# A change to a kernel

A Trainium2 kernel in raw Bass for eight cores. Each change is traced through the code before it is run; then its result is given, and at the end why.

## The inputs

The reference program's inputs, by name, type and shape, before any split over the cores:

~~~text
x: float32 [32, 128, 128]
ctx_1024: float32 [32, 77, 128]
g_xattn: float32 [2]
g_ffn: float32 [2]
L0_xattn_Wq: float32 [128, 128]
L0_xattn_Wkv: float32 [128, 256]
L0_xattn_Wo: float32 [128, 128]
L0_xattn_bo: float32 [128]
L0_ffn_W_enc: float32 [128, 256]
L0_ffn_b_enc: float32 [256]
L0_ffn_W_s2c: float32 [256, 64]
L0_ffn_b_s2c: float32 [64]
L0_ffn_Wr: float32 [64, 8]
L0_ffn_br: float32 [8]
L0_ffn_W1: float32 [8, 64, 128]
L0_ffn_b1: float32 [8, 128]
L0_ffn_W2: float32 [8, 128, 64]
L0_ffn_b2: float32 [8, 64]
L0_ffn_W_c2s: float32 [64, 256]
L0_ffn_b_c2s: float32 [256]
L0_ffn_W_dec: float32 [256, 128]
L0_ffn_b_dec: float32 [128]
L0_ffn_ln_g: float32 [128]
L0_ffn_ln_b: float32 [128]
L1_xattn_Wq: float32 [128, 128]
L1_xattn_bq: float32 [128]
L1_xattn_Wk: float32 [128, 128]
L1_xattn_bk: float32 [128]
L1_xattn_Wv: float32 [128, 128]
L1_xattn_bv: float32 [128]
L1_ffn_Wg: float32 [8, 128]
L1_ffn_routing_bias: float32 [8]
L1_ffn_W1: float32 [8, 341, 128]
L1_ffn_W2: float32 [8, 341, 128]
L1_ffn_W3: float32 [8, 128, 341]
L1_ffn_Ws1: float32 [341, 128]
L1_ffn_Ws2: float32 [341, 128]
L1_ffn_Ws3: float32 [128, 341]
~~~

## The kernel

This version passes the check below. Parts that the changes do not touch are left out, as marked.

~~~python
from contextlib import ExitStack
import numpy as np
import concourse.bass as bass
from concourse import mybir
CORES = 8
BATCHES, T, S, D = 32, 128, 77, 128
B = BATCHES // CORES
NB = 2
G = B // NB
GT = NB * T
AT, AS = B * T, B * S
HEADS = 16
HD = D // HEADS
NQ = 4
QUADS = HEADS // NQ
QR = NQ * HD
# ... lines 17 to 46 left out
RING = 8
PARTS = 4
W3_ORDER = (PARTS - 1, *range(PARTS - 1))
SMALL = [("ws", at[0], at[1], to) for at, to in (
    ((0, 512), 0), ((512, 1024), 512), ((WS["c2s"][0], NS_COLS), WK["c2s"][0]))]
PIECES = SMALL + [(w, i * W1C // PARTS, (i + 1) * W1C // PARTS, i * W1C // PARTS) for w, order in (
    ("w1", range(PARTS)), ("w2", range(PARTS)), ("w3", W3_ORDER)) for i in order]
PIECE = max(b - a for _, a, b, _ in PIECES)
class Signal:
    def __init__(self, sem, per):
        self.sem, self.per = sem, per
    def upto(self, g, k=None):
        return g * self.per + (self.per if k is None else k)
class Norm:
    def __init__(self, signal, sb, name, groups, n, tile, *stages):
        self.n, self.tile = n, tile
# ... lines 63 to 69 stand in the diff
    def mean(self, g, t):
        return self.mv[:, g * self.n + t, 0:1]
    def inverse(self, g, t):
        return self.work[:, 2, g * self.n + t:g * self.n + t + 1]
    def vector_stat(self, nc, g, t):
        nc.vector.bn_stats(self.stats[:, g * self.n + t, :], self.tile(g, t)).then_inc(self.steps.sem, 1)
    def vector_moment(self, nc, dve, g, t):
        dve.wait_ge(self.steps.sem, self.steps.upto(g, t + 1))
        nc.vector.bn_aggr(self.mv[:, g * self.n + t, :], self.stats[:, g * self.n + t, :]).then_inc(self.steps.sem, 1)
    def vector_moments(self, nc, dve, g):
        for t in range(self.n):
            self.vector_stat(nc, g, t)
        for t in range(self.n):
            self.vector_moment(nc, dve, g, t)
    def pool_inverse(self, nc, pool, g, exponent):
        v, y = (self.work[:, k, g * self.n:(g + 1) * self.n] for k in (0, 2))
        pool.wait_ge(self.steps.sem, self.steps.upto(g, 2 * self.n))
        nc.gpsimd.tensor_scalar(v, self.mv[:, g * self.n:(g + 1) * self.n, 1], 1.0, EPS, ALU.mult, ALU.add)\
# ... lines 88 to 93 stand in the diff
            nc.vector.tensor_scalar(out[:, t, :], self.tile(g, t), self.mean(g, t), self.inverse(g, t),
                                    ALU.subtract, ALU.mult).then_inc(self.rows.sem, 1)
    def tensor_turn(self, nc, pe, g, bank, rows, ident):
        for t in range(self.n):
            pe.wait_ge(self.rows.sem, self.rows.upto(g, t + 1))
            last = nc.tensor.transpose(bank[:, t * D:(t + 1) * D], rows[:, t, :], ident)
        last.then_inc(self.turned.sem, 1)
    def scalar_full(self, nc, act, g, bank, out):
        act.wait_ge(self.turned.sem, self.turned.upto(g))
        nc.scalar.copy(out, bank[:, 0:self.n * T]).then_inc(self.full.sem, 1)
    def scalar_high(self, nc, act, g, bank, high):
        act.wait_ge(self.turned.sem, self.turned.upto(g))
        nc.scalar.copy(high, bank[:, 0:self.n * T]).then_inc(self.high.sem, 1)
    def vector_low(self, nc, dve, g, bank, high, low):
        dve.wait_ge(self.high.sem, self.high.upto(g))
        nc.vector.tensor_tensor(low, bank[:, 0:self.n * T], high.bitcast(F32), ALU.subtract).then_inc(self.low.sem, 1)
# ... lines 110 to 112 left out
def unfold_step(nc, dve, unfold, made, g, step, t, v):
# ... lines 114 to 118 left out
    if step == "halve":
        last = nc.vector.tensor_scalar(v, t, -0.5, 0.5, ALU.mult, ALU.add)
# ... lines 121 to 124 left out
    else:
        last = nc.vector.tensor_tensor(t, t, t, ALU.mult)
    last.then_inc(unfold.sem, 1)
class Router:
    def __init__(self, signal, sb, name, k, tri, ident, extra, by_tanh):
# ... lines 130 to 143 left out
        self.steps = signal(f"{name}_steps", 9)
# ... lines 145 to 148 left out
        self.turned = signal(f"{name}_turned", 1)
# ... lines 150 to 152 left out
    def vector_logits(self, nc, dve, g, bank, bias):
        if g:
            dve.wait_ge(self.steps.sem, self.steps.upto(g - 1))
            dve.wait_ge(self.ranks.sem, self.ranks.upto(g - 1))
        nc.vector.tensor_tensor(self.lg[:, :, :], bank[:, 0:NB * E0].rearrange("p (t e) -> p t e", e=E0),
                                bias.rearrange("p (o e) -> p o e", o=1).to_broadcast([T, NB, E0]), ALU.add)\
            .then_inc(self.logits.sem, 1)
    def vector_shift(self, nc, dve, g):
        own = self.lg.rearrange("p t (e o) -> p t e o", o=1).to_broadcast([T, NB, E0, E0])
        other = self.lg.rearrange("p t (o e) -> p t o e", o=1).to_broadcast([T, NB, E0, E0])
        dve.wait_ge(self.logits.sem, self.logits.upto(g))
        nc.vector.tensor_reduce(self.top[:, :], self.lg[:, :, :], AX.X, ALU.max).then_inc(self.steps.sem, 1)
        nc.vector.tensor_tensor(self.eq[:, :, :, :], other, own, ALU.is_equal).then_inc(self.compared.sem, 1)
        nc.vector.tensor_tensor(self.gr[:, :, :, :], other, own, ALU.is_gt).then_inc(self.compared.sem, 1)
        dve.wait_ge(self.steps.sem, self.steps.upto(g, 1))
        nc.vector.tensor_tensor(self.d[:, :, :], self.lg[:, :, :], self.wide(self.top), ALU.subtract)\
            .then_inc(self.steps.sem, 1)
    def scalar_exp(self, nc, act, g):
        act.wait_ge(self.steps.sem, self.steps.upto(g, 2))
        if self.by_tanh:
            nc.scalar.activation(self.ex[:, :, :], self.d[:, :, :], ACT.Tanh, scale=TANH_SCALE).then_inc(self.exp.sem, 1)
# ... lines 174 to 178 left out
    def vector_step(self, nc, dve, g, i):
        if i in UNFOLD_STEPS:
            unfold_step(nc, dve, self.unfold, self.exp, g, i, self.ex[:, :, :], self.d[:, :, :])
        elif i == 0:
# ... lines 183 to 185 left out
            nc.vector.tensor_tensor(eq, eq, tri, ALU.mult).then_inc(self.ranks.sem, 1)
# ... lines 187 to 190 left out
        elif i == 2:
            dve.wait_ge(self.ranks.sem, self.ranks.upto(g))
            nc.vector.tensor_reduce(self.rank[:, :, :], self.gr[:, :, :, :], AX.X, ALU.add).then_inc(self.steps.sem, 1)
        elif i == 3:
            dve.wait_ge(self.steps.sem, self.steps.upto(g, 3))
# ... lines 196 to 199 left out
            nc.vector.scalar_tensor_tensor(out=self.em[:, :, :], in0=self.rank[:, :, :], scalar=self.k - 0.5,
                                           in1=self.ex[:, :, :], op0=ALU.is_lt, op1=ALU.mult).then_inc(self.steps.sem, 1)
        elif i == 4:
            dve.wait_ge(self.steps.sem, self.steps.upto(g, 4))
            nc.vector.tensor_reduce(self.tot[:, :], self.em[:, :, :], AX.X, ALU.add).then_inc(self.steps.sem, 1)
        elif i == 5:
            dve.wait_ge(self.steps.sem, self.steps.upto(g, 5))
            nc.vector.reciprocal(self.tot[:, :], self.tot[:, :]).then_inc(self.steps.sem, 1)
        elif i == 6:
            dve.wait_ge(self.steps.sem, self.steps.upto(g, 6))
            if g:
                dve.wait_ge(self.turned.sem, self.turned.upto(g - 1))
            nc.vector.tensor_tensor(self.d[:, :, :], self.em[:, :, :], self.wide(self.tot), ALU.mult)\
                .then_inc(self.steps.sem, 1)
            nc.vector.tensor_tensor(self.parts[:, :, 0:E0].bitcast(F32R), self.em[:, :, :], self.wide(self.tot), ALU.mult)\
                .then_inc(self.steps.sem, 1)
        else:
            n = self.n
            dve.wait_ge(self.steps.sem, self.steps.upto(g, 8))
            nc.vector.tensor_tensor(self.parts[:, :, n:n + E0].bitcast(F32R), self.d[:, :, :], self.parts[:, :, 0:E0],
                                    ALU.subtract).then_inc(self.steps.sem, 1)
    def tensor_turn(self, nc, pe, g, bank):
        pe.wait_ge(self.steps.sem, self.steps.upto(g))
        for t in range(NB):
            last = nc.tensor.transpose(bank[:, t * T:(t + 1) * T], self.parts[:, t, :], self.ident)
        last.then_inc(self.turned.sem, 1)
    def scalar_keep(self, nc, act, g, bank, out):
        act.wait_ge(self.turned.sem, self.turned.upto(g))
# ... lines 228 to 237 left out
def build(nc, x_d, ctxt_d, gates_d, wa_d, rows_d, const_d, ws_d, wf_d, wl_d, sel0_d, sel1_d, w1_d, w2_d, w3_d, out_d):
    with ExitStack() as ctx:
        def sb(name, shape, dt=F32):
            return ctx.enter_context(nc.sbuf_tensor(name, shape, dt))
        def signal(name, per=1):
            return Signal(ctx.enter_context(nc.semaphore(name)), per)
# ... lines 244 to 264 left out
        def wcol(name, i=0, n=None, rows=128):
            a, b = WF[name]
            return wf[0:rows, a:b] if n is None else wf[0:rows, a + i * n:a + (i + 1) * n]
# ... lines 268 to 282 left out
        zeroed = signal("zeroed")
        exponent_set = signal("exponent_set")
        sel0_zeroed, parts_zeroed, sel1_zeroed, rows_zeroed = (
            signal("sel0_zeroed"), signal("parts_zeroed", 2), signal("sel1_zeroed"), signal("rows_zeroed", 2))
        idle_ready = signal("idle_ready")
        half_b = sb("half_b", [128, 4])
        gl = sb("gl", [128, 2, D])
        f_xn = sb("f_xn", [T, G, NB, D])
        f_xt = sb("f_xt", [D, G, GT])
        te, tm = sb("te", [128, 2, GT]), sb("tm", [128, 2, GT])
        half_w = sb("half_w", [128, 2 * 2 * M0 + 2 * D])
        ones = sb("ones", [128, 128])
        idle = sb("idle", [128, 512], BF16)
        c_bias, dec_row = sb("c_bias", [128, 1]), sb("dec_row", [128, D])
        c32 = sb("c32", [128, GT])
        cs = sb("cs", [128, G, GT], F32R)
# ... lines 299 to 305 stand in the diff
        halves, gl_ready = signal("halves", 2), signal("gl_ready")
        bias_made, bias_ready = signal("bias_made"), signal("bias_ready", 2)
        enc_made, enc_tanh = signal("enc_made"), signal("enc_tanh", 2)
        c_made, c_full, c_high, c_ready, l_made = (signal(n) for n in ("c_made", "c_full", "c_high", "c_ready", "l_made"))
        z_made, g_made, r_ready, hp_ready, y_made = (
            signal(n, E0) for n in ("z_made", "g_made", "r_ready", "hp_ready", "y_made"))
        ys_high, ys_ready, m_made, d_made = (signal(n) for n in ("ys_high", "ys_ready", "m_made", "d_made"))
        m_tanh, dn_ready, f_bias, f_done = signal("m_tanh", 2), signal("dn_ready", NB), signal("f_bias"), signal("f_done", NB)
        bqs, bvt = sb("bqs", [128, 1]), sb("bvt", [128, D])
        kt, v1 = sb("kt", [D, AS]), sb("v1", [S, AT])
# ... lines 316 to 322 stand in the diff
        small_ready = signal("small_ready", 4)
        k1_made, k1_ready, v1_made, v1_ready = (signal(n) for n in ("k1_made", "k1_ready", "v1_made", "v1_ready"))
        q1_made, q1_ready, s_made, s_top, ss1_ready, ex1_ready, ex1_tanh = (
            signal(n) for n in ("q1_made", "q1_ready", "s_made", "s_top", "ss1_ready", "ex1_ready", "ex1_tanh"))
        ex1_halved, ex1_inverse, ex1_unfold = (signal(n) for n in ("ex1_halved", "ex1_inverse", "ex1_unfold"))
        tot_steps, p_turned, pt_ready, o_made, a_bias = (
            signal("tot_steps", 3), signal("p_turned"), signal("pt_ready"), signal("o_made"), signal("a_bias"))
        a_done, l1_made = signal("a_done", NB), signal("l1_made")
        h1_made, h2_made, gate_made, si_ready, ab_ready, ag_ready, ah_ready, al_ready, down_made = (
            signal(n, CH) for n in ("h1_made", "h2_made", "gate_made", "si_ready", "ab_ready", "ag_ready", "ah_ready",
                                    "al_ready", "down_made"))
        al_last = signal("al_last")
        od_ready, od_turned, x_out, stored = signal("od_ready"), signal("od_turned"), signal("x_out"), signal("stored", 16)
        a0_norm = Norm(signal, sb, "a0_norm", 1, B, lambda g, t: x[:, t, :], "rows")
        x_turned, xt_ready = signal("x_turned"), signal("xt_ready")
        k_made, kcs, kf_ready, kb_ready = signal("k_made", 2), signal("kcs", 2), signal("kf_ready"), signal("kb_ready", NQ - 1)
# ... lines 339 to 366 left out
        with ExitStack() as l1:
# ... lines 368 to 372 left out
            a_xn, b_xn = sb1("a_xn", [T, NB, D]), sb1("b_xn", [T, NB, D])
# ... lines 374 to 417 left out
        with nc.Block() as block:
            @block.sync
            def _(sp_):
# ... lines 421 to 440 left out
                for g in range(G):
# ... lines 442 to 444 left out
                sp_.wait_ge(stored.sem, 16 * G)
            @block.gpsimd
            def _(pool):
# ... lines 448 to 457 left out
                def ffn_bias(g):
                    pool.wait_ge(gl_ready.sem, 1)
                    pool.wait_ge(f_norm.rows.sem, f_norm.rows.upto(g))
                    nc.gpsimd.tensor_tensor(xh_of(g), xh_of(g), gl[:, 1:2, :].to_broadcast([T, NB, D]), ALU.add)\
                        .then_inc(f_bias.sem, 1)
                def attention_bias(g):
                    pool.wait_ge(small_ready.sem, 4)
                    pool.wait_ge(a_norm.rows.sem, a_norm.rows.upto(g))
# ... lines 466 to 480 left out
                nc.gpsimd.memset(sel0[:, :].bitcast(F32), 0.0).then_inc(sel0_zeroed.sem, 1)
                nc.gpsimd.memset(router0.parts[:, :, :], 0.0).then_inc(parts_zeroed.sem, 1)
                nc.gpsimd.memset(router1.parts[:, :, :], 0.0).then_inc(parts_zeroed.sem, 1)
                pool.wait_ge(sel0_zeroed.sem, 1)
                nc.gpsimd.dma_start(sel0[0:2 * E0, :], sel0_d.bitcast(F32R)).then_inc(sel0_in.sem, 16)
                pool.wait_ge(zeroed.sem, 3)
                nc.gpsimd.memset(vx[:, :, :, HD:HD + 1], 1.0).then_inc(zeroed.sem, 1)
                pool.wait_ge(exponent_set.sem, 1)
                a0_norm.pool_inverse(nc, pool, 0, exponent)
                pool.wait_ge(zeroed.sem, 4)
                pool.wait_ge(v_part.sem, 2)
                nc.gpsimd.tensor_tensor(vx_parts[:, :, :, 2, 0:HD], vr1.rearrange(heads, b=B, h=HEADS),
                                        vx_parts[:, :, :, 1, 0:HD], ALU.subtract).then_inc(v_third.sem, 1)
                pool.wait_ge(v_third.sem, 1)
                for u in range(UNITS):
# ... lines 496 to 504 stand in the diff
                        nc.gpsimd.memset(sel1[:, :].bitcast(F32), 0.0).then_inc(sel1_zeroed.sem, 1)
                ffn_bias(0)
                after_attention0(pool)
                pool.wait_ge(sel1_zeroed.sem, 1)
                nc.gpsimd.dma_start(sel1[0:2 * (E1 + 1), :], sel1_d.bitcast(F32R)).then_inc(sel1_in.sem, 16)
                piece_low_(small)
                ffn_bias(1)
                for i in range(small + 1, small + 3):
                    piece_low_(i)
# ... lines 514 to 519 stand in the diff
                b_norm.pool_inverse(nc, pool, 0, exponent)
                d_norm.pool_inverse(nc, pool, 1, exponent)
                for i in range(after_w2 - 2, after_w2 + 2):
                    piece_low_(i)
                for n in range(G * CH - LAST):
# ... lines 525 to 530 stand in the diff
                        piece_low_(after_w2 + 2)
                    if n == 8:
                        piece_low_(after_w2 + 3)
                    if n == 5:
                        attention_bias(1)
            @block.scalar
            def _(act):
                def exps(u):
                    act.wait_ge(t_full.sem, u + 1)
                    if u >= 2:
                        act.wait_ge(p2_ready.sem, u - 1)
                    nc.scalar.activation(p32[:, u % 2, :], bank_t[u % 2][0:S, :], ACT.Exp)
                    if u >= 4:
                        act.wait_ge(pv_done.sem, u - 3)
                    nc.scalar.activation(p1[:, u % 4, :], bank_t[u % 2][0:S, :], ACT.Exp).then_inc(p1_ready.sem, 1)
                def turned(b):
                    act.wait_ge(on_turned.sem, b + 1)
                    nc.scalar.copy(ot[:, b % 2, :], bank_w[:, 0:T]).then_inc(ot_ready.sem, 1)
# ... lines 549 to 554 stand in the diff
                    act.wait_ge(enc_made.sem, g + 1)
                    if g == 0:
                        act.wait_ge(halves.sem, 2)
                    if g:
                        act.wait_ge(c_made.sem, g)
                    for i in range(2):
                        nc.scalar.activation(te[:, i, :], bank_f[g][:, i * GT:(i + 1) * GT], ACT.Tanh,
                                             bias=half_b[:, i:i + 1], scale=0.5).then_inc(enc_tanh.sem, 1)
                def front_input(g):
                    act.wait_ge(c_made.sem, g + 1)
                    if g == 0:
                        act.wait_ge(bias_ready.sem, 2)
                    if g:
                        act.wait_ge(l_made.sem, g)
                        act.wait_ge(c_ready.sem, g)
                    nc.scalar.activation(c32[:, :], bank_f[g][:, 0:GT], ACT.Identity, bias=c_bias[:, :])\
                        .then_inc(c_full.sem, 1)
                    nc.scalar.activation(cs[:, g, :], bank_f[g][:, 0:GT], ACT.Identity, bias=c_bias[:, :])\
# ... lines 573 to 575 left out
                def relu(n):
# ... lines 577 to 579 left out
                    nc.scalar.activation(r[:, n % 2, :], bank_z[n % 2][:, 0:GT], ACT.Relu, bias=wcol("b1", n % E0, 1))\
# ... lines 581 to 586 left out
                def tail_tanh(g):
# ... lines 588 to 590 left out
                    for i in range(2):
                        nc.scalar.activation(tm[:, i, :], bank_c[:, i * GT:(i + 1) * GT], ACT.Tanh,
                                             bias=half_b[:, 2 + i:3 + i], scale=0.5).then_inc(m_tanh.sem, 1)
                def a_turned_rows(g):
                    if g:
                        act.wait_ge(q1_made.sem, g)
                    a_norm.scalar_full(nc, act, g, bank_p, a_xt[:, :])
                def a_queries(g):
# ... lines 599 to 603 left out
                    nc.scalar.activation(qt[:, :], bank_p[:, 0:GT], ACT.Identity, bias=bqs[:, :], scale=D ** -0.5)\
                        .then_inc(q1_ready.sem, 1)
                def a_exps(g):
# ... lines 607 to 610 left out
                    if g:
                        nc.scalar.activation(ex1[:, :, :], ss1[:, :, :], ACT.Tanh, scale=TANH_SCALE)\
# ... lines 613 to 649 left out
                for j in range(NQ - 1):
                    nc.scalar.activation(kb[:, j, :, :], kf.rearrange("d (b s) -> d b s", b=B), ACT.Copy,
                                         scale=cc("mask")[:, j:j + 1]).then_inc(kb_ready.sem, 1)
# ... lines 653 to 656 left out
                act.wait_ge(v_rest.sem, 1)
                nc.scalar.copy(vx_parts[:, :, :, 1, 0:HD], vr1.rearrange(heads, b=B, h=HEADS)).then_inc(v_part.sem, 1)
                for u in range(UNITS):
                    exps(u)
                    if u == 0:
                        queries_turned(1)
                    if u == 2:
                        act.wait_ge(small_in.sem, 32)
                        nc.scalar.activation(tg[:, :], g_raw[:, :], ACT.Tanh).then_inc(gate_tanh.sem, 1)
                        act.wait_ge(wf_in.sem, 16)
                        nc.scalar.mul(half_w[:, :], wf[:, WF["s2c"][0]:WF["dec"][1]], 0.5).then_inc(halves.sem, 1)
                        nc.scalar.mul(half_b[:, :], wf[:, WF["b_enc"][0]:WF["b_c2s"][1]], 0.5).then_inc(halves.sem, 1)
                    if u in (2 * QUADS - 1, 3 * QUADS - 1):
                        turned(u // QUADS - 1)
                    if u == 6:
                        act.wait_ge(bias_made.sem, 1)
# ... lines 673 to 678 stand in the diff
                piece_high_(0)
                front_input(0)
                piece_high_(1)
                turned(B - 1)
                act.wait_ge(k1_made.sem, 1)
                nc.scalar.activation(kt[:, :], bank_s[0][:, 0:AS], ACT.Identity, bias=lcol("bk")).then_inc(k1_ready.sem, 1)
                piece_high_(2)
                nc.scalar.mul(gl.rearrange("p a d -> p (a d)"), wf[:, WF["ln_g"][0]:WF["ln_b"][1]], tg[:, 2:3])\
                    .then_inc(gl_ready.sem, 1)
                act.wait_ge(v1_made.sem, 1)
                nc.scalar.copy(v1[:, :], bank_s[1][0:S, :]).then_inc(v1_ready.sem, 1)
                router0.scalar_exp(nc, act, 0)
                piece_high_(small)
# ... lines 692 to 697 stand in the diff
                for e in range(2, E0):
                    relu(e)
                    if e == 4:
                        front_input(1)
                    if e in (3, 6):
                        piece_high_(small + e // 3)
                tail_high(0)
                router0.scalar_exp(nc, act, 1)
                piece_high_(small + 3)
                tail_tanh(0)
                relu(E0)
                front_keep(1)
# ... lines 710 to 715 stand in the diff
                a_queries(0)
                tail_high(1)
                a_exps(0)
                a_turned(0)
                tail_tanh(1)
                for i in range(small + 6, after_w2 + 2):
                    piece_high_(i)
                nc.scalar.activation(table[:, :], tg[:, 0:1], ACT.Silu)
                b_high(0)
                router1.scalar_exp(nc, act, 0)
                for n in range(G * CH):
                    silu(n)
                    if n == 9:
                        a_exps(1)
                    if n == 21:
                        router1.scalar_exp(nc, act, 1)
                    if n >= 2:
                        chunk_high(n - 2)
                    if n == 2:
                        piece_high_(after_w2 + 2)
                    if n == 5:
# ... lines 737 to 742 stand in the diff
                        a_queries(1)
                    if n == 11:
                        a_turned(1)
                    if n == 18:
                        b_high(1)
                    if n == CH:
                        b_keep(1)
                    if n == CH + DOWN_LAG:
                        output(0)
                chunk_high(G * CH - 2)
                chunk_high(G * CH - 1)
                output(1)
            @block.vector
            def _(dve):
                def rotate(made, n, table, out, of, batches, done):
                    dve.wait_ge(made.sem, n)
                    out = out.rearrange("d (b t) -> d b t", b=batches)
                    nc.vector.tensor_tensor(
                        out, of.rearrange("d (b t) -> d b t", b=batches),
                        cc(table).rearrange("d (o t) -> d o t", o=1).to_broadcast(list(out.shape)), ALU.mult)\
# ... lines 763 to 768 left out
                def shift(u):
# ... lines 770 to 777 left out
                    parts = bank_o[b % 2][:, 0:HEADS * VP].rearrange("t (h n c) -> t h c n", h=HEADS, n=3)
                    nc.vector.tensor_reduce(sums(), parts, AX.X, ALU.add).then_inc(o_sum.sem, 1)
                def output_inverse(b):
                    dve.wait_ge(o_sum.sem, b + 1)
                    nc.vector.reciprocal(rec[:, b % 2, :], sums()[:, :, HD]).then_inc(o_rec.sem, 1)
                def output_divide(b):
                    dve.wait_ge(o_rec.sem, b + 1)
                    if b >= 2:
                        dve.wait_ge(on_turned.sem, b - 1)
                    nc.vector.tensor_tensor(on[:, b % 2, :, :], sums()[:, :, 0:HD],
                                            rec[:, b % 2, :].rearrange("t (h o) -> t h o", o=1)
                                            .to_broadcast([T, HEADS, HD]), ALU.mult).then_inc(on_ready.sem, 1)
                def residual0(b):
                    dve.wait_ge(w_done.sem, b + 1)
                    nc.vector.scalar_tensor_tensor(out=x[:, b, :], in0=bank_w[:, T:T + D], scalar=tg[:, 0:1],
                                                   in1=x[:, b, :], op0=ALU.mult, op1=ALU.add).then_inc(x_done.sem, 1)
# ... lines 794 to 801 stand in the diff
                    low = cs[M0:128, g, :]
                    nc.vector.tensor_tensor(low, c32[M0:128, :], low.bitcast(F32), ALU.subtract).then_inc(c_ready.sem, 1)
                def front_logits(g):
                    dve.wait_ge(l_made.sem, g + 1)
                    router0.vector_logits(nc, dve, g, bank_f[g], wcol("br"))
                    router0.vector_shift(nc, dve, g)
                def gated0(n):
                    dve.wait_ge(r_ready.sem, n + 1)
                    dve.wait_ge(g_made.sem, n + 1)
                    if n >= 3:
                        dve.wait_ge(y_made.sem, n - 2)
                    nc.vector.tensor_tensor(hp[:, n % 3, :], bank_g[n % 2][:, 0:GT], r[:, n % 2, :], ALU.mult)\
                        .then_inc(hp_ready.sem, 1)
                def tail_low(g):
                    dve.wait_ge(ys_high.sem, g + 1)
                    nc.vector.tensor_tensor(ys[M0:128, :], bank_y[M0:128, 0:GT], ys[M0:128, :].bitcast(F32), ALU.subtract)\
                        .then_inc(ys_ready.sem, 1)
                def tail_centre(g, t):
                    dve.wait_ge(gl_ready.sem, 1)
                    if g:
                        dve.wait_ge(f_done.sem, f_done.upto(g - 1))
                    dve.wait_ge(d_norm.steps.sem, d_norm.steps.upto(g, NB + t + 1))
                    nc.vector.scalar_tensor_tensor(out=dn[:, t, :], in0=bank_dec[g][:, t * D:(t + 1) * D],
                                                   scalar=d_norm.mean(g, t), in1=gl[:, 0, :], op0=ALU.subtract,
                                                   op1=ALU.mult).then_inc(dn_ready.sem, 1)
                def tail_add(g):
                    dve.wait_ge(d_norm.steps.sem, d_norm.steps.upto(g))
                    dve.wait_ge(dn_ready.sem, dn_ready.upto(g))
                    dve.wait_ge(f_bias.sem, g + 1)
                    for t in range(NB):
                        nc.vector.scalar_tensor_tensor(out=x[:, g * NB + t, :], in0=dn[:, t, :],
                                                       scalar=d_norm.inverse(g, t), in1=x[:, g * NB + t, :],
                                                       op0=ALU.mult, op1=ALU.add).then_inc(f_done.sem, 1)
# ... lines 835 to 844 stand in the diff
                    nc.vector.tensor_reduce(top[:, :], scores, AX.X, ALU.max).then_inc(s_top.sem, 1)
                    dve.wait_ge(s_top.sem, g + 1)
                    if g:
                        dve.wait_ge(ex1_ready.sem, g)
                    nc.vector.tensor_tensor(ss1[:, :, :], scores,
                                            top.rearrange("t (b o) -> t b o", o=1).to_broadcast([T, NB, S]),
                                            ALU.subtract).then_inc(ss1_ready.sem, 1)
                def a_halve():
                    dve.wait_ge(ex1_tanh.sem, 1)
                    nc.vector.tensor_scalar(ss1[:, :, :], ex1[:, :, :], -0.5, 0.5, ALU.mult, ALU.add)\
                        .then_inc(ex1_halved.sem, 1)
                def a_invert(t):
                    dve.wait_ge(ex1_halved.sem, 1)
                    nc.vector.reciprocal(ss1[:, t, :], ss1[:, t, :]).then_inc(ex1_inverse.sem, 1)
                def a_unfold():
                    dve.wait_ge(ex1_inverse.sem, NB)
                    nc.vector.tensor_scalar(ex1[:, :, :], ss1[:, :, :], -1.0, None, ALU.add).then_inc(ex1_unfold.sem, 1)
                    for k in range(2):
                        dve.wait_ge(ex1_unfold.sem, k + 1)
                        nc.vector.tensor_tensor(ex1[:, :, :], ex1[:, :, :], ex1[:, :, :], ALU.mult)\
                            .then_inc(ex1_unfold.sem, 1)
                def a_totals(g):
# ... lines 867 to 876 left out
                    nc.vector.tensor_scalar(tot[:, :], tot[:, :], tg[:, 1:2], None, ALU.mult).then_inc(tot_steps.sem, 1)
                def a_residual(g):
# ... lines 879 to 881 left out
                    for t in range(NB):
                        nc.vector.scalar_tensor_tensor(out=x[:, g * NB + t, :], in0=bank_p[:, t * D:(t + 1) * D],
                                                       scalar=tot[:, t:t + 1], in1=x[:, g * NB + t, :], op0=ALU.mult,
# ... lines 885 to 888 left out
                def b_rows(g):
                    if g:
                        dve.wait_ge(b_norm.turned.sem, g)
                    b_norm.vector_rows(nc, dve, g, b_xn[:, :, :])
# ... lines 893 to 898 left out
                def product(n):
# ... lines 900 to 906 left out
                    nc.vector.tensor_tensor(out, bank_h2[n % 2][:, 0:GT], si[:, n % 2, :], ALU.mult)\
                        .then_inc(ab_ready.sem, 1)
                def gated1(n):
# ... lines 910 to 915 left out
                    nc.vector.tensor_tensor(ag[:, n % 3, :], bank_gate[:, 0:GT], ab[:, n % 3, :], ALU.mult)\
                        .then_inc(ag_ready.sem, 1)
                def add_output(g):
                    dve.wait_ge(od_turned.sem, g + 1)
                    nc.vector.scalar_tensor_tensor(out=xh_of(g), in0=bank_p[:, 0:GT].rearrange("t (b d) -> t b d", b=NB),
                                                   scalar=tg[:, 3:4], in1=xh_of(g), op0=ALU.mult, op1=ALU.add)\
                        .then_inc(x_out.sem, 1)
                def rows0(t):
                    nc.vector.tensor_scalar(xn[:, t, :], x[:, t, :], a0_norm.mean(0, t), a0_norm.inverse(0, t),
                                            ALU.subtract, ALU.mult).then_inc(a0_norm.rows.sem, 1)
# ... lines 926 to 928 left out
                def quad_queries(c, g):
                    rows = slice(c * QR, (c + 1) * QR)
                    dve.wait_ge(qcs.sem, 2 * g + 2)
                    nc.vector.tensor_tensor(half(qz[rows, c, :], g), bank_q[g][1][rows, 0:GT], half(qc[rows, :], g), ALU.add)\
# ... lines 933 to 940 left out
                dve.wait_ge(a0_norm.steps.sem, a0_norm.steps.upto(0))
# ... lines 942 to 949 left out
                nc.vector.tensor_scalar(kb[:, NQ - 1, :, :], kf.rearrange("d (b s) -> d b s", b=B),
                                        cc("mask")[:, NQ - 1:NQ], None, ALU.mult).then_inc(kb_last.sem, 1)
# ... lines 952 to 955 left out
                for u in range(UNITS):
                    maximum(u)
                    shift(u)
# ... lines 959 to 973 left out
                        output(u // QUADS - 2)
                    if u in (2 * QUADS + 2, 3 * QUADS + 2):
                        if u // QUADS == 2:
                            dve.wait_ge(gate_tanh.sem, 1)
                        residual0(u // QUADS - 2)
                        if u // QUADS == 3:
                            front_norm(0)
                    if u == 2 * QUADS + 1:
                        dve.wait_ge(wl_in.sem, 16)
                        dve.wait_ge(parts_zeroed.sem, 2)
                        nc.vector.memset(router1.parts[:, :, E1:E1 + 1], 1.0).then_inc(small_ready.sem, 1)
                        nc.vector.memset(router1.parts[:, :, 2 * E1 + 1:2 * E1 + 2], 0.0).then_inc(small_ready.sem, 1)
                        nc.vector.tensor_scalar(bqs[:, :], lcol("bq"), D ** -0.5, None, ALU.mult)\
                            .then_inc(small_ready.sem, 1)
                        dve.wait_ge(gate_tanh.sem, 1)
# ... lines 989 to 995 stand in the diff
                front_logits(0)
# ... lines 997 to 1003 stand in the diff
                    if e == 5:
                        front_input_low(1)
                tail_low(0)
                front_logits(1)
                router0.vector_gates(nc, dve, 1)
                dve.wait_ge(d_made.sem, 1)
                d_norm.vector_moments(nc, dve, 0)
                for t in range(NB):
                    tail_centre(0, t)
                for e in range(E0):
# ... lines 1014 to 1021 stand in the diff
                a_totals(0)
                a_residual(0)
                b_norm_(0)
                dve.wait_ge(d_made.sem, G)
                d_norm.vector_moments(nc, dve, 1)
                b_rows(0)
                for t in range(NB):
                    tail_centre(1, t)
                b_low(0)
                b_logits(0)
                router1.vector_step(nc, dve, 0, router1.plan[0])
                for n in range(G * CH):
                    if 2 <= n < G * CH - 1:
                        gated1(n - 2)
                    if n == 10:
                        a_invert(1)
                    router_steps = router1.plan[slice(*ROUTER_STEPS.get(n, (0, 0)))]
                    for k in router_steps[:1]:
                        router1.vector_step(nc, dve, 1, k)
                    product(n)
                    if n == G * CH - 2:
                        gated1(n - 1)
                    if n == 0:
                        for k in router1.plan[1:6]:
                            router1.vector_step(nc, dve, 0, k)
                        tail_add(1)
                    if n == 1:
                        dve.wait_ge(f_done.sem, f_done.upto(1))
                        for t in range(NB):
                            a_norm.vector_stat(nc, 1, t)
                            router1.vector_step(nc, dve, 0, router1.plan[6 + t])
                        for t in range(NB):
                            a_norm.vector_moment(nc, dve, 1, t)
# ... lines 1055 to 1062 stand in the diff
                        a_halve()
                        a_invert(0)
                    if n == 10:
                        a_unfold()
                    if n == 11:
                        a_totals(1)
                    if n == 12:
                        a_residual(1)
                    if n == 13:
                        b_norm_(1)
                    if n == 17:
                        b_rows(1)
                    if n == 19:
                        b_low(1)
                    if n == 20:
                        b_logits(1)
# ... lines 1079 to 1082 left out
                for n in range(G * CH - LAST, G * CH):
# ... lines 1084 to 1088 left out
            def _(pe):
# ... lines 1090 to 1139 left out
                def front_turn(g):
                    f_norm.tensor_turn(nc, pe, g, bank_f[g], f_xn[:, g, :, :], ident)
                def front_encode(g):
                    pe.wait_ge(f_norm.full.sem, g + 1)
# ... lines 1144 to 1232 left out
                def tail_decode_rows(g):
                    if g == 0:
                        pe.wait_ge(router0.ready.sem, 1)
                    else:
                        pe.wait_ge(hp_ready.sem, G * E0)
# ... lines 1238 to 1248 left out
                def a_turn(g):
# ... lines 1250 to 1253 left out
                    a_norm.tensor_turn(nc, pe, g, bank_p, a_xn, ident)
                def a_queries(g):
                    pe.wait_ge(a_norm.full.sem, g + 1)
# ... lines 1257 to 1267 left out
                def a_turn_weights(g):
# ... lines 1269 to 1272 left out
                    if g == 0:
                        pe.wait_ge(router0.ready.sem, G)
# ... lines 1275 to 1288 left out
                def b_logits(g):
                    pe.wait_ge(b_norm.full.sem, g + 1)
# ... lines 1291 to 1299 left out
                def up(n):
# ... lines 1301 to 1303 left out
                    if n == 0:
                        pe.wait_ge(piece_low.sem, after_w2)
                        pe.wait_ge(r_ready.sem, G * E0)
                        pe.wait_ge(hp_ready.sem, G * E0)
                    if n == 1:
                        pe.wait_ge(dn_ready.sem, dn_ready.upto(G - 1))
# ... lines 1310 to 1313 left out
                    if n >= 2:
                        if n < G * CH - 1:
# ... lines 1316 to 1319 left out
                def spread_gate1(n):
# ... lines 1321 to 1323 left out
                    if c == 0:
                        if g == 0:
                            pe.wait_ge(sel1_in.sem, 16)
                            pe.wait_ge(ys_ready.sem, G)
# ... lines 1328 to 1340 left out
                def last_down(chunks):
                    out = bank_d[G - 1][:, 0:GT]
# ... lines 1343 to 1347 left out
                    for n in chunks:
                        if n >= G * CH - LAST:
                            pe.wait_ge(al_last.sem, n + 1 - (G * CH - LAST))
                        else:
                            pe.wait_ge(al_ready.sem, n + 1)
                        nc.tensor.matmul(out, w_of(w3h, w3l, ORDER[n])[0], al[:, n % 4, :], start=False,
                                         stop=n == G * CH - 1).then_inc(down_made.sem, 1)
                def turn_output(g):
                    pe.wait_ge(od_ready.sem, g + 1)
                    pe.wait_ge(router1.logits.sem, G)
# ... lines 1358 to 1370 left out
                def turn_queries(g):
                    if g:
                        pe.wait_ge(v_rest.sem, 1)
                    for t in range(NB):
                        pe.wait_ge(a0_norm.rows.sem, g * NB + t + 1)
# ... lines 1376 to 1478 left out
                for n in range(G * CH):
                    up(n)
                    if n == G * CH - 2:
# ... lines 1482 to 1506 left out
                down(G * CH - DOWN_LAG)
                last_down(range(G * CH - DOWN_LAG + 1, G * CH))
# ... lines 1509 to 1511 left out
def _constants():
# ... lines 1513 to 1522 left out
    scale = np.float32(HD ** -0.5)
    put("ident", np.eye(128, dtype=np.float32))
    put("cosq", cos * scale)
    put("sinq", sin * scale)
# ... lines 1527 to 1538 left out
def _pack(at, total, parts, rows=128):
    out = np.zeros((rows, total), np.float32)
# ... lines 1541 to 1545 left out
def _weights(i):
# ... lines 1547 to 1550 left out
    rows = lambda v: np.broadcast_to(v.reshape(1, -1), (128, v.size))
# ... lines 1552 to 1556 left out
    wf = _pack(WF, NF_COLS, {
# ... lines 1558 to 1561 left out
        "b_c2s": i["L0_ffn_b_c2s"].reshape(2, 128).T, "br": rows(i["L0_ffn_br"]),
        "ln_g": rows(i["L0_ffn_ln_g"]), "ln_b": rows(i["L0_ffn_ln_b"])})
    wl = _pack(WL, NL_COLS, {
        "q": i["L1_xattn_Wq"].T, "k": i["L1_xattn_Wk"].T, "v": i["L1_xattn_Wv"].T,
        "bq": i["L1_xattn_bq"].reshape(128, 1), "bk": i["L1_xattn_bk"].reshape(128, 1), "bv": rows(i["L1_xattn_bv"]),
        "wg": i["L1_ffn_Wg"].T, "rb": rows(i["L1_ffn_routing_bias"])})
# ... lines 1568 to 1573 left out
    return {
        "gates": np.broadcast_to(np.concatenate([i["g_xattn"], i["g_ffn"]]).reshape(1, 4), (128, 4)),
        "wa": np.concatenate([wq, wq[:, swap], wk, wk[:, swap], wv, i["L0_xattn_Wo"]], 1),
        "rows": np.concatenate([i["L0_xattn_bo"], i["L0_ffn_b_dec"]]).reshape(1, 2 * D), "const": const, "ws": ws,
        "wf": wf, "wl": wl, "sel0": sel0, "sel1": sel1, "w1": w1, "w2": w2,
        "w3": w3.reshape(CH, 128, D).transpose(1, 0, 2).reshape(128, W1C)}
def kernel(**inputs):
# ... lines 1581 to 1585 left out
    for core in range(CORES):
        own = slice(core * B, (core + 1) * B)
        in_maps.append({"in_x": np.ascontiguousarray(i["x"][own]),
                        "in_ctxt": np.ascontiguousarray(i["ctx_1024"][own].reshape(AS, D).T), **weights})
# ... lines 1590 to 1595 left out
~~~

## The check

Each version is built for the chip and then run in the instruction-level simulator with its race detector on. The run must end, and the outputs must be finite and agree with the reference within bounds. A version can fail by a data race, a semaphore race, a deadlock, NaN or inf, wrong values, a read of memory that it has not written, or a refusal by the build. The simulator fills memory that was never written with NaN and refuses most reads of bytes that still belong to an earlier tile.

## Change 1, to the kernel above

~~~diff
--- before.py
+++ after.py
@@ -63,7 +63,8 @@
         self.stats = sb(f"{name}_stats", [128, groups * n, 6])
         self.mv = sb(f"{name}_mv", [128, groups * n, 2])
         self.work = sb(f"{name}_work", [128, 3, groups * n])
-        self.steps = signal(f"{name}_steps", 2 * n + 2)
+        self.by_scalar = "shift" in stages
+        self.steps = signal(f"{name}_steps", 2 * n + (3 if self.by_scalar else 2))
         self.rows, self.turned, self.full, self.high, self.low = (
             signal(f"{name}_{stage}", n if stage == "rows" else 1) if stage in stages else None
             for stage in ("rows", "turned", "full", "high", "low"))
@@ -88,6 +89,18 @@
             .then_inc(self.steps.sem, 1)
         pool.wait_ge(self.steps.sem, self.steps.upto(g, 2 * self.n + 1))
         nc.gpsimd.tensor_tensor(y, v, exponent[:, 0:self.n], ALU.pow).then_inc(self.steps.sem, 1)
+    def pool_shift(self, nc, pool, g):
+        own = slice(g * self.n, (g + 1) * self.n)
+        pool.wait_ge(self.steps.sem, self.steps.upto(g, 2 * self.n + 2))
+        nc.gpsimd.tensor_tensor(self.work[:, 1, own], self.mv[:, own, 0], self.work[:, 2, own], ALU.mult)
+        nc.gpsimd.tensor_scalar(self.work[:, 1, own], self.work[:, 1, own], -1.0, None, ALU.mult)\
+            .then_inc(self.steps.sem, 1)
+    def scalar_rows(self, nc, act, g, out):
+        act.wait_ge(self.steps.sem, self.steps.upto(g))
+        for t in range(self.n):
+            nc.scalar.activation(out[:, t, :], self.tile(g, t), ACT.Identity,
+                                 bias=self.work[:, 1, g * self.n + t:g * self.n + t + 1], scale=self.inverse(g, t))\
+                .then_inc(self.rows.sem, 1)
     def vector_rows(self, nc, dve, g, out):
         dve.wait_ge(self.steps.sem, self.steps.upto(g))
         for t in range(self.n):
@@ -299,7 +312,8 @@
         gt0 = sb("gt0", [128, G, GT], F32R)
         ys = sb("ys", [128, GT], F32R)
         dn = sb("dn", [T, NB, D])
-        f_norm = Norm(signal, sb, "f_norm", G, NB, lambda g, t: x[:, g * NB + t, :], "rows", "turned", "full")
+        f_norm = Norm(signal, sb, "f_norm", G, NB, lambda g, t: x[:, g * NB + t, :], "rows", "turned", "full",
+                      "shift")
         bank_dec = [banks[7], banks[3]]
         d_norm = Norm(signal, sb, "d_norm", G, NB, lambda g, t: bank_dec[g][:, t * D:(t + 1) * D])
         router0 = Router(signal, sb, "router0", K0, cc("tri"), ident, 0, False)
@@ -316,7 +330,8 @@
         top, tot = sb("top", [T, NB]), sb("tot", [T, NB])
         xh1, xl1 = sb("xh1", [D, G, GT], F32R), sb("xl1", [D, G, GT], F32R)
         gt1 = sb("gt1", [128, G, GT], F32R)
-        a_norm = Norm(signal, sb, "a_norm", G, NB, lambda g, t: x[:, g * NB + t, :], "rows", "turned", "full")
+        a_norm = Norm(signal, sb, "a_norm", G, NB, lambda g, t: x[:, g * NB + t, :], "rows", "turned", "full",
+                      "shift")
         b_norm = Norm(signal, sb, "b_norm", G, NB, lambda g, t: x[:, g * NB + t, :], "rows", "turned", "full", "high",
                       "low")
         router1 = Router(signal, sb, "router1", K1, cc("tri"), ident, 1, True)
@@ -496,9 +511,11 @@
                     second_part(u)
                     if u == UNITS - 4:
                         f_norm.pool_inverse(nc, pool, 0, exponent)
+                        f_norm.pool_shift(nc, pool, 0)
                 for i in range(small):
                     if i == small - 1:
                         f_norm.pool_inverse(nc, pool, 1, exponent)
+                        f_norm.pool_shift(nc, pool, 1)
                     piece_low_(i)
                     if i == 1:
                         pool.wait_ge(pv_done.sem, UNITS)
@@ -514,6 +531,7 @@
                 d_norm.pool_inverse(nc, pool, 0, exponent)
                 piece_low_(small + 3)
                 a_norm.pool_inverse(nc, pool, 0, exponent)
+                a_norm.pool_shift(nc, pool, 0)
                 for i in range(small + 4, after_w2 - 2):
                     piece_low_(i)
                 attention_bias(0)
@@ -525,6 +543,7 @@
                     chunk_low(n)
                     if n == 1:
                         a_norm.pool_inverse(nc, pool, 1, exponent)
+                        a_norm.pool_shift(nc, pool, 1)
                     if n == 11:
                         b_norm.pool_inverse(nc, pool, 1, exponent)
                     if n == 3:
@@ -549,6 +568,12 @@
                 def piece_high_(i):
                     act.wait_ge(piece_in[i % RING].sem, 16 * (i // RING + 1))
                     nc.scalar.copy(piece(high_of, i), came(i)).then_inc(piece_high.sem, 1)
+                def front_rows(g):
+                    f_norm.scalar_rows(nc, act, g, f_xn[:, g, :, :])
+                def a_rows(g):
+                    if g:
+                        act.wait_ge(a_norm.turned.sem, g)
+                    a_norm.scalar_rows(nc, act, g, a_xn[:, :, :])
                 def front_turned(g):
                     f_norm.scalar_full(nc, act, g, bank_f[g], f_xt[:, g, :])
                 def front_tanh(g):
@@ -673,6 +698,7 @@
                         nc.scalar.activation(c_bias[:, :], bank_m[:, 0:1], ACT.Identity, bias=wcol("b_s2c"))\
                             .then_inc(bias_ready.sem, 1)
                         nc.scalar.copy(dec_row[:, :], bank_m[:, 2:2 + D]).then_inc(bias_ready.sem, 1)
+                front_rows(0)
                 front_turned(0)
                 turned(B - 2)
                 front_tanh(0)
@@ -692,6 +718,7 @@
                 after_attention0(act)
                 relu(0)
                 front_keep(0)
+                front_rows(1)
                 front_turned(1)
                 relu(1)
                 front_tanh(1)
@@ -710,6 +737,8 @@
                 relu(E0 + 1)
                 for e in range(2, E0):
                     relu(E0 + e)
+                    if e == 5:
+                        a_rows(0)
                     if e % 3 == 0:
                         piece_high_(small + 3 + e // 3)
                 a_turned_rows(0)
@@ -737,6 +766,8 @@
                         piece_high_(after_w2 + 3)
                     if n == 3:
                         b_keep(0)
+                    if n == 5:
+                        a_rows(1)
                     if n == 6:
                         a_turned_rows(1)
                     if n == 7:
@@ -794,8 +825,6 @@
                 def front_norm(g):
                     dve.wait_ge(x_done.sem, NB * (g + 1))
                     f_norm.vector_moments(nc, dve, g)
-                def front_rows(g):
-                    f_norm.vector_rows(nc, dve, g, f_xn[:, g, :, :])
                 def front_input_low(g):
                     dve.wait_ge(c_full.sem, g + 1)
                     dve.wait_ge(c_high.sem, g + 1)
@@ -835,10 +864,6 @@
                 def a_norm_(g):
                     dve.wait_ge(f_done.sem, f_done.upto(g))
                     a_norm.vector_moments(nc, dve, g)
-                def a_rows(g):
-                    if g:
-                        dve.wait_ge(a_norm.turned.sem, g)
-                    a_norm.vector_rows(nc, dve, g, a_xn[:, :, :])
                 def a_shift(g):
                     scores = bank_p[:, 0:NB * S].rearrange("t (b s) -> t b s", b=NB)
                     dve.wait_ge(s_made.sem, g + 1)
@@ -989,7 +1014,6 @@
                         nc.vector.tensor_scalar(bvt[:, :], lcol("bv"), tg[:, 1:2], None, ALU.mult)\
                             .then_inc(small_ready.sem, 1)
                 output(B - 2)
-                front_rows(0)
                 residual0(B - 2)
                 output(B - 1)
                 front_input_low(0)
@@ -997,7 +1021,6 @@
                 residual0(B - 1)
                 front_norm(1)
                 router0.vector_gates(nc, dve, 0)
-                front_rows(1)
                 after_attention0(dve)
                 for e in range(E0):
                     gated0(e)
@@ -1014,8 +1037,6 @@
                     if e == 3:
                         tail_add(0)
                         a_norm_(0)
-                    if e == 6:
-                        a_rows(0)
                     gated0(E0 + e)
                 a_shift(0)
                 tail_low(1)
@@ -1055,8 +1076,6 @@
                             router1.vector_step(nc, dve, 0, router1.plan[8 + t])
                         for k in router1.plan[10:]:
                             router1.vector_step(nc, dve, 0, k)
-                    if n == 5:
-                        a_rows(1)
                     if n == 8:
                         a_shift(1)
                     if n == 9:
~~~

### Trace

1. The diff, hunk by hunk.
   - `Norm.__init__`: `by_scalar`; `steps` gets 2n+3 per group when `"shift"` is a stage, else 2n+2.
   - New `pool_shift` (GpSimd, `work[:, 1, own]`) and `scalar_rows` (ScalarE, `rows` semaphore).
   - `f_norm` and `a_norm` gain `"shift"`; `b_norm`, `d_norm` and `a0_norm` do not.
   - GpSimd: `pool_shift` follows each of the four `pool_inverse` calls of `f_norm` and `a_norm`.
   - ScalarE: new `front_rows` and `a_rows`, called before `front_turned(0)`, before `front_turned(1)`, at e == 5 and at n == 5.
   - VectorE: `front_rows`, `a_rows` and their four calls are removed.

2. Counts on `steps`. With n = NB = 2, per is 7 for the two changed norms. Group 0: two `bn_stats` bring it to 2, two `bn_aggr` to 4, the pool's `tensor_scalar` to 5, `pow` to 6, and the last line of `pool_shift` to 7. `pool_shift` waits `upto(0, 2*2+2)` = 6, and `scalar_rows` waits `upto(0)` = 7. Group 1: the `bn_aggr` waits are 8 and 9, the pool waits are 11, 12 and 13, and the rows wait is 14. The first instruction of `pool_shift` carries no increment, so the counted increments are 7 and the constant fits. `b_norm` and `d_norm` keep 6. The counts close.

3. Does removing VectorE's `vector_rows` wait let group 1 increments of `steps` meet group 0 waits? Formerly `front_rows(0)` held VectorE to 6 before `front_norm(1)`. Now VectorE runs `front_input_low(0)` first, which has `dve.wait_ge(c_full.sem, g + 1)`. That increment comes from ScalarE's `front_input(0)`, placed after `front_rows(0)`, whose wait requires 7. So group 0 is complete before the next `bn_stats`. For `a_norm`, `a_shift(0)` waits `s_made` 1. The scores rest on the queries, for which `pe.wait_ge(a_norm.full.sem, g + 1)` rests on `turned` and on `rows`, hence on 7. `a_norm.vector_stat(nc, 1, t)` comes later on VectorE. This closes.

4. `pool_shift`, operand by operand. The first line is
   `nc.gpsimd.tensor_tensor(self.work[:, 1, own], self.mv[:, own, 0], self.work[:, 2, own], ALU.mult)`.
   `mv` is finished at count 4 and `work[:, 2]` at 6, and the wait is for 6, so its inputs are ordered. All are SBUF and all operands are [128, 2], so the engine may use them.
   The second line is
   `nc.gpsimd.tensor_scalar(self.work[:, 1, own], self.work[:, 1, own], -1.0, None, ALU.mult)`.
   It reads exactly the bytes the first line wrote and writes them again. What orders the read after the write? The first line has no `.then_inc`, and there is no `wait_ge` between the two. No semaphore can report the first instruction's completion before the second one reads.

5. Could GpSimd's program order stand in for that wait? Both instructions cover 128 partitions with the same layout, so each Q7 core reads back partitions it wrote itself. The Trainium skill's GPSIMD page says completion of an instruction gates only what waits on its semaphore and does not hold back the next Pool instruction. Its explicit stale-read case is a different core's partitions; it states no guarantee that a core's own write has landed before its next instruction reads. There, write completion is the data having landed in SBUF, not merely having been pushed by the core. So queue order alone does not show the write complete before the next instruction reads.
   The kernel's own discipline agrees. `pool_inverse`, just above, writes `v`, increments `steps`, then waits `2 * self.n + 1` before `pow` reads `v` on the same engine. The VectorE chains (`a_unfold`, `a_totals`) count each link likewise. In `pool_shift` the read-after-write and write-after-write pair on `work[:, 1, own]` has no ordering edge at all.
   First trip: `f_norm`, group 0, own = 0:2, at u == UNITS - 4. The three other calls repeat it: `f_norm` own = 2:4, `a_norm` own = 0:2, `a_norm` own = 2:4. Every schedule contains the unordered pair, since nothing conditional separates the lines.

6. `scalar_rows`. It computes `scale*x + bias` with scale = inverse and bias = -(mean*inverse), the same algebra as subtract then multiply. Scale and bias are [128, 1] SBUF columns, which the Trainium skill's ScalarE page allows as per-partition pointers. Waiting `upto(g)` covers `work[:, 2]` (6) and the final `work[:, 1]` (7). `x` is ordered through `bn_stats`, which followed `x_done` or `f_done`. The operands close.

7. Overwriting `x` after the moved reads. `ffn_bias(g)` has `pool.wait_ge(f_norm.rows.sem, f_norm.rows.upto(g))`, and that signal now comes from ScalarE's reads; `tail_add` waits `f_bias`. `attention_bias` waits `a_norm.rows` likewise. Whether `a_residual` waits `a_bias` is in lines left out, so no claim is made there. `f_xn` is per group. `a_xn` is reused, and `a_rows(1)` keeps `act.wait_ge(a_norm.turned.sem, g)`. The visible ones close.

8. Does moving rows to ScalarE form a cycle? `front_rows(0)` follows all `exps`. The pool's group 0 call at u = 12 waits for VectorE's `front_norm(0)` at u = 14, which needs ScalarE's `turned(1)`, placed after `exps(11)`; `exps(11)` needs `p2_ready` 10, reached by second parts 0 to 9, before the pool's wait. That closes. `front_rows(1)` stands behind `relu(0)` on ScalarE. A cycle would form if PE placed `front_turn(1)` before the matmul feeding `relu(0)`; PE's call order there is left out, so nothing is concluded. `a_rows(0)` at e == 5 needs VectorE's `a_norm_(0)` at e == 3, and `a_rows(1)` at n == 5 needs VectorE and pool work at n == 1. No visible line closes a cycle.

9. PSUM hand-over. PE's `front_turn(0)` formerly learned through VectorE's `rows` that `output(B - 2)` had been issued and completed up to that point. ScalarE's signal does not carry this. Which banks `bank_f` shares, and PE's other waits, are left out, so this stays open and undecided.

10. Weighing. The certain fault is the uncounted `tensor_tensor` in `pool_shift`, followed at once by an in-place `tensor_scalar` on the same bytes, reached first at the pool's u = 12. The race detector should report it there, ahead of any possible trouble from steps 8 and 9. Numerically the result could still be right if the write lands in time, but the access is unordered. The forecast is a data race on `f_norm`'s `work[:, 1, 0:2]`.

Verdict before the run: it fails with a data race (chance of passing: 7 in 100).

### Result

The version failed with a data race.

~~~text
RaceCondition: Single-core race (core 0)
READ(f_norm_work) without proper synchronization with prior op WRITE(f_norm_work) which is Pool instruction #36, but this READ is only synchronized with Pool instructions through #35.
Prior Instruction I-155 :  PL TensorTensor wait:S[f_norm_steps]>=6 out=[dt.float32@f_norm_work_set+4:[[12, 128], [1, 2]]] in=[dt.float32@f_norm_mv_set:[[8, 128], [2, 2]], dt.float32@f_norm_work_set+8:[[12, 128], [1, 2]]] op=AluOpType.mult 
Current Instruction I-156 :  PL TensorScalarPtr out=[dt.float32@f_norm_work_set+4:[[12, 128], [1, 2]]] in=[dt.float32@f_norm_work_set+4:[[12, 128], [1, 2]], -1] op0=AluOpType.mult reverse0=False op1=AluOpType.bypass reverse1=False apply_transpose=False is_tensor_scalar_addr=False is_scalar_tensor_tensor=False is_tensor_tensor_scan=False negate_second_output=False  update:S[f_norm_steps]++1
~~~

## Trying a fix

Steps 4 and 5 of the trace found this: Pool #36, I-155, writes `work[:, 1, own]` uncounted, and I-156 reads it. A repair needs an increment on I-155, a wait for 2n+3 = 7, and 2n+4 = 8 counts per group. One edit mends all four calls.

~~~diff
--- before.py
+++ after.py
@@ -65,5 +65,5 @@
         self.work = sb(f"{name}_work", [128, 3, groups * n])
         self.by_scalar = "shift" in stages
-        self.steps = signal(f"{name}_steps", 2 * n + (3 if self.by_scalar else 2))
+        self.steps = signal(f"{name}_steps", 2 * n + (4 if self.by_scalar else 2))
         self.rows, self.turned, self.full, self.high, self.low = (
             signal(f"{name}_{stage}", n if stage == "rows" else 1) if stage in stages else None
@@ -93,5 +93,7 @@
         own = slice(g * self.n, (g + 1) * self.n)
         pool.wait_ge(self.steps.sem, self.steps.upto(g, 2 * self.n + 2))
-        nc.gpsimd.tensor_tensor(self.work[:, 1, own], self.mv[:, own, 0], self.work[:, 2, own], ALU.mult)
+        nc.gpsimd.tensor_tensor(self.work[:, 1, own], self.mv[:, own, 0], self.work[:, 2, own], ALU.mult)\
+            .then_inc(self.steps.sem, 1)
+        pool.wait_ge(self.steps.sem, self.steps.upto(g, 2 * self.n + 3))
         nc.gpsimd.tensor_scalar(self.work[:, 1, own], self.work[:, 1, own], -1.0, None, ALU.mult)\
             .then_inc(self.steps.sem, 1)
~~~

The read now waits for the write's own count: 7 in group 0 and 15 in group 1. The rows waits become 8 and 16, and `b_norm` and `d_norm` keep six counts. No tensor or semaphore is added. The remaining risk is what the first race may have hidden: the PSUM hand-over of step 9 or the order of ScalarE against the left-out PE calls. A pass is somewhat more likely than not. Chance of passing: 66 in 100.

The patched version passed the check.

The patched version passed, which confirms the repaired order and counts in the simulator; it was not run on a chip. The patch cures the fault. The rows stay on ScalarE, and nothing of the change is given up. Pool now waits once more in each call, between two dependent instructions. The one helper serves all four calls, and no other place shows the slip.

## Why change 1 failed

The deciding rule is that Pool queue order is not completion. The run enforces it, and the Trainium skill's GPSIMD page says that completion gates what waits on the instruction's semaphore. Before the change `work[:, 1, own]` had no use in the printed lines: VectorE's rows took mean and inverse directly, and `pool_inverse` counted its first write and waited for it.

On a chip harm is unclear. Both operands start at the same partition, so each core reads back only its own partitions, and the skill's explicit stale case is a different core's. Not run.

The trace in hindsight. Steps 4 and 5 decided it and hold: the uncounted first instruction and the in-place read, with Pool order rejected as completion. Step 2's counts also hold for the failing version, but they showed only that the waits could be reached, not that each link was counted.

Steps 8 and 9 rested on left-out PE lines and were left open. The patched version keeps the rows on ScalarE in the same places, so its pass settles both doubts for the simulator: no deadlock from `front_rows(1)` and no reported race from the `bank_f` hand-over. It likewise settles step 7's left-out `a_bias` wait there.

To carry over. When a change makes an instruction read what an earlier instruction of the same compute engine wrote, check that a wait for a count that shows the write complete, or an explicit drain, stands between them, and that a per-group total includes any increment added for it.
